# A change to a kernel

A Trainium2 kernel in raw Bass. Each change is traced through the code before it is run; then its result is given, and at the end why.

## The inputs

From the reference program:

~~~python
kernel_name = 'mk_xattn_seq_d1_seqx_r2_5eebc4'
~~~

The reference program's inputs, by name, type and shape:

~~~text
x: float32 [2, 2048, 512]
ctx_768: float32 [2, 77, 384]
mask_BxS2_if1: int32 [2, 77]
L0_xattn_Wq: float32 [512, 4096]
L0_xattn_Wk: float32 [384, 4096]
L0_xattn_Wv: float32 [384, 4096]
L0_xattn_Wo: float32 [4096, 512]
L0_xattn_gamma: float32 [512]
L0_xattn_beta: float32 [512]
~~~

## The kernel

This version passes the check below. Parts that the changes do not touch are left out, as marked.

~~~python
from contextlib import ExitStack
import concourse.bass as bass
from concourse import mybir
F32 = mybir.dt.float32
F32R = mybir.dt.float32r
I32 = mybir.dt.int32
ALU = mybir.AluOpType
ACT = mybir.ActivationFunctionType
AX_X = mybir.AxisListType.X
P = 128
BANK = 512
EPS = 1e-5
DMA_INC = 16
HALF_LOWEST = -3.0e38
PAD_FROM = 96
STRIP = 32
class Shapes:
    def __init__(self, x_tiles, ctx_t, w_proj, w_out, mask):
# ... lines 19 to 23 left out
        self.batches, self.keys = mask.shape
# ... lines 25 to 27 left out
        self.row = self.heads * self.keys
        self.half = self.row // 2
# ... lines 30 to 32 left out
        self.kept_half = self.kept_row // 2
        self.slot = self.keys + self.keys % 2
        self.main = P // self.batches
        self.rest = self.keys - self.main
        self.rest_toks = self.batches * self.rest
        self.rest_rows = self.heads * self.rest
        self.key_t = -(-self.row // P)
        self.per_batch = self.tiles // self.batches
        assert self.toks == self.batches * self.keys and self.half <= BANK and self.heads % 2 == 0
        assert 2 * self.toks <= BANK and self.model <= BANK and self.dim_t == self.model_t == 4
        assert 0 < self.rest_toks <= STRIP and self.rest_rows <= P and self.heads * self.main == (self.key_t - 1) * P
        assert self.batches == 2 and self.kept % 2 == 0 and self.heads // 2 * self.slot <= BANK
def build(nc, x_tiles, x_rows, ctx_t, wk, wq_t, wv, wo, mask, gamma, beta, out, turned):
# ... lines 46 to 52 stand in the diff
    FREE_VW = 3
    FULL_PROJ, FULL_OUT = 3, 2
    RESTS_OF_VECTOR = (USES - 1,)
    STRIPS = P // STRIP
    NPAIRS = T // 2
    A11, A12, A22, S1, S2, S3, S4 = range(7)
# ... lines 59 to 61 left out
    KT = s.model_t // 2
    T_ORDER = (T1, T3, T2, T4)
# ... lines 64 to 67 left out
    with ExitStack() as stack:
        def sb(name, shape, dt=F32):
            return stack.enter_context(nc.sbuf_tensor(name, shape, dt))
        def sem(name):
            return stack.enter_context(nc.semaphore(name))
# ... lines 73 to 87 left out
        with ExitStack() as late:
            def lt(name, shape, dt=F32):
                return late.enter_context(nc.sbuf_tensor(name, shape, dt))
            xo_lo0 = lt("xo_lo0", [P, 7, KT, P], F32R)
            x_sum = lt("x_sum", [P, 4, KT, P])
            xo_hi0 = lt("xo_hi0", [P, 7, KT, P], F32R)
            xo_lo1 = lt("xo_lo1", [P, 7, KT, P], F32R)
# ... lines 95 to 101 stand in the diff
        with ExitStack() as raw:
            w_proj_sb = [raw.enter_context(nc.sbuf_tensor(f"w_proj{n}", [P, s.dim_t, s.ctx_t, P], F32))
                         for n in range(W_RING)]
# ... lines 105 to 116 left out
        def vw_and_proj(name, n):
            with ExitStack() as early:
                early.enter_context(nc.sbuf_tensor(f"vw_first{n}", [P, FREE_VW, s.batches, s.model], F32R))
                w_proj_hi.append(early.enter_context(nc.sbuf_tensor(f"w_proj_hi{n}", [P, s.dim_t, s.ctx_t, P], F32R)))
            with ExitStack() as early:
                early.enter_context(nc.sbuf_tensor(f"vw_taken{n}", [P, FREE_VW, s.batches, s.model], F32R))
# ... lines 123 to 130 left out
        with ExitStack() as spare:
            first_keys = spare.enter_context(nc.sbuf_tensor("first_keys", [P, s.dim_t, s.toks], F32))
# ... lines 133 to 137 left out
        t_hi1 = sb("t_hi1", [P, 3, KT, s.kept_half], F32R)
        sb("gap13", [P, 3 * KT * (s.half - s.kept_half)])
        t_hi, t_lo = [t_hi0, t_hi1], [t_lo0, t_lo1]
# ... lines 141 to 148 stand in the diff
        inv_sums = sb("inv_sums", [P, H])
        stats = sb("stats", [P, 15])
        mean_var = [sb(f"mean_var{n}", [P, 2]) for n in range(2)]
        rstd0 = sb("rstd0", [P, 1])
        with ExitStack() as early:
            def et(name, shape, dt=F32):
                return early.enter_context(nc.sbuf_tensor(name, shape, dt))
# ... lines 156 to 159 left out
            v_rest = [et(f"v_rest{n}", [P, s.dim_t, STRIP]) for n in range(2)]
            ctx_turned = et("ctx_turned", [P, s.ctx_t, s.toks])
# ... lines 162 to 170 stand in the diff
        kv_full = [prob1[:, 0:s.kept_row].rearrange("p (m k) -> p m k", m=s.dim_t),
# ... lines 172 to 178 stand in the diff
        pairs = [stack.enter_context(nc.psum_tensor(f"pair{n}", [P, 2, 512], F32)) for n in range(4)]
        ps_scores = pairs[1::-1]
        bank_a = ps_scores[0][:, 0, :]
        ps_pt = pairs[2]
        pt_blocks = ps_pt[:, :, :].rearrange("p a n -> p (a n)")[:, 0:s.key_t * P]\
# ... lines 184 to 187 left out
        HALF_HEADS = s.heads // 2
        slots = [pair[:, :, 0:HALF_HEADS * s.slot].rearrange("p a (h k) -> p a h k", k=s.slot) for pair in ps_scores]
        (scores_a, scores_e), (kept_a, kept_e) = [[slots[0][:, n, :, 0:keys] for n in range(2)] for keys in (s.keys, s.kept)]
# ... lines 191 to 209 left out
        pe_pt, pe_out = sem("pe_pt"), sem("pe_out")
# ... lines 211 to 214 left out
        act_exp, act_pt_hi = sem("act_exp"), sem("act_pt_hi")
# ... lines 216 to 218 left out
        act_exp_a, act_seed, act_x_in = sem("act_exp_a"), sem("act_seed"), sem("act_x_in")
        dve_mask, dve_ctx_lo, dve_o_lo = sem("dve_mask"), sem("dve_ctx_lo"), sem("dve_o_lo")
        dve_kv_lo, dve_rest = sem("dve_kv_lo"), sem("dve_rest")
        dve_a_lo, dve_vw_lo = sem("dve_a_lo"), sem("dve_vw_lo")
        dve_max, dve_inv, dve_prob = sem("dve_max"), sem("dve_inv"), sem("dve_prob")
        dve_pt_lo, dve_resid, dve_stats, dve_mv = sem("dve_pt_lo"), sem("dve_resid"), sem("dve_stats"), sem("dve_mv")
        pool_eps, dve_t, dve_t_lo = sem("pool_eps"), sem("dve_t"), sem("dve_t_lo")
        dve_comb, dve_half_max = sem("dve_comb"), sem("dve_half_max")
        dve_rel, dve_first_keys, act_last_key = sem("dve_rel"), sem("dve_first_keys"), sem("act_last_key")
        dve_centred, dve_last = sem("dve_centred"), sem("dve_last")
        pool_const, pool_p_lo = sem("pool_const"), sem("pool_p_lo")
        pool_rstd, pool_out = sem("pool_rstd"), sem("pool_out")
        pool_sum, pool_xo_lo = sem("pool_sum"), sem("pool_xo_lo")
# ... lines 232 to 238 stand in the diff
        def apart(p):
            return p < APART
# ... lines 241 to 244 left out
        def keys_put(p):
            return 3 if apart(p) else 4 if batch_of(p) == 0 else 6
# ... lines 247 to 274 left out
        def head_cols(t, half, h):
            rows = t[:, 2 * half:2 * half + 2, :, h * s.kept:(h + 1) * s.kept]
            apart = s.kept_row + (place(h, 1) - h) * s.kept
# ... lines 278 to 282 left out
        def block_of(chunk, tile, half):
            cols = slice(half * KT * P, (half + 1) * KT * P)
            return xt_in[chunk % XT_RING][:, tile, cols].rearrange("p (k q) -> p k q", q=P)
# ... lines 286 to 309 left out
        def mains_of(t):
            return t.rearrange("p (j k) -> p j k", k=2 * s.keys)[:, :, s.rest:s.rest + P]
# ... lines 312 to 327 left out
        def xo_lo_done(p, n):
            return SPLITS * p + n
# ... lines 330 to 352 left out
        def steps_of(n):
            at = T_ORDER.index(n)
            return range(T_STEPS[T_ORDER[at - 1]] if at else 0, T_STEPS[n])
        def t_done(n, b):
# ... lines 357 to 371 stand in the diff
            return 2 * p // s.per_batch
        def new_batch(p):
            return 2 * p % s.per_batch == 0
# ... lines 375 to 377 left out
        def _(sp):
            xt_v = x_tiles.rearrange("t p k q -> p t (k q)")
            x_v = x_rows.rearrange("(t p) n -> p t n", p=P)
            def load_xt(c):
                if c < XT_RING:
                    sp.wait_ge(dve_first_keys, 2)
# ... lines 384 to 395 left out
            def load_w_proj(u):
                src = (wk, wv)[u // H][u % H]
# ... lines 398 to 407 left out
            def load_w_out(u):
                src = (wq_t, wo)[u // H][u % H]
                if u >= W_RING:
                    sp.wait_ge(pe_outp, 2 * (u - W_RING + 1))
                if u == 0:
                    for half in range(2):
                        sp.dma_start(half_cols(w_out_sb[0], half), half_cols(src, half)).then_inc(ld_third[half], DMA_INC)
                else:
                    sp.dma_start(w_out_sb[u % W_RING][:, :, :, :], src).then_inc(ld_w_out[u % W_RING], DMA_INC)
            def store(t):
                sp.wait_ge(pool_out, t + 1)
                if t == LAST - 1:
                    sp.wait_ge(dve_last, 1)
# ... lines 421 to 440 stand in the diff
                sp.dma_start(rest_rows[place(h, 0) * rest_of:(place(h, 0) + 1) * rest_of, :, :],
                             strip_sb[0:rest_of, :, :]).then_inc(ld_rest, DMA_INC)
                for n in range(2):
                    b = 1 - n
                    to = place(h + n, b) * rest_of
                    sp.dma_start(rest_rows[to:to + rest_of, b, :], strip_sb[rest_of:2 * rest_of, n, :])\
                      .then_inc(ld_rest, DMA_INC)
            sp.dma_start(ctx_sb[:, :, :], ctx_t).then_inc(ld_ctx, DMA_INC)
            load_w_proj(0)
            for u in range(USES):
# ... lines 451 to 457 left out
                if u == H:
                    sp.dma_start(gamma_sb[:, :], gamma.partition_broadcast(P)).then_inc(ld_gamma, DMA_INC)
                    sp.dma_start(beta_sb[:, :], beta.partition_broadcast(P)).then_inc(ld_beta, DMA_INC)
# ... lines 461 to 464 left out
            sp.wait_ge(pe_outp, 2 * USES)
# ... lines 466 to 468 left out
                load_xt(c)
            for p in range(2, NPAIRS):
# ... lines 471 to 482 stand in the diff
                    sp.wait_ge(dve_last, 2)
                    sp.dma_start(out[t * P:(t + 1) * P, 0:COLS], out_sb[t % OUT_RING][:, 0:COLS])\
                      .then_inc(stored[t % OUT_RING], DMA_INC)
                else:
                    store(t)
            for n in range(OUT_RING):
                sp.wait_ge(stored[n], DMA_INC * len(range(n, T, OUT_RING)))
            sp.wait_ge(stored_last, DMA_INC)
        @block.tensor
        def _(pe):
            def open_gaps_of_e():
                pe.wait_ge(dve_prob, T - 1)
# ... lines 495 to 621 left out
            def first_product(p):
# ... lines 623 to 625 left out
                pe.wait_ge(pool_xo_lo, xo_lo_done(p, 1))
                product(p, kept_a, A11, right(a_hi, b, 0, 0), right(a_lo, b, 0, 0), False)
# ... lines 628 to 634 stand in the diff
                    pe.wait_ge(dve_comb, sums_before(p))
                product(p, kept_b, S2, t_at(t_hi, a_hi, T2, b), t_at(t_lo, a_lo, T2, b), apart(p))
            def product_s1(p):
# ... lines 638 to 644 stand in the diff
            def first_products(p):
                first_product(p)
                if apart(p):
# ... lines 648 to 654 left out
                pe.wait_ge(act_a11, p + 1)
                product(p, kept_a, A12, right(a_hi, b, 1, 0), right(a_lo, b, 1, 0), False)
# ... lines 657 to 663 stand in the diff
                product_s4(p)
                product_on_b(p)
            def product_s4(p):
                b = batch_of(p)
                pe.wait_ge(dve_comb, sums_before(p) + (2 if apart(p) else 1))
                product(p, kept_d if apart(p) else kept_e, S4, right(a_hi, b, 1, 1), right(a_lo, b, 1, 1), apart(p))
            def product_on_b(p):
                b = batch_of(p)
                pe.wait_ge(pool_xo_lo, xo_lo_done(p, 4))
                pe.wait_ge(dve_comb, sums_before(p) + (3 if apart(p) else 2))
                product(p, kept_b, A22, t_at(t_hi, a_hi, T4, b), t_at(t_lo, a_lo, T4, b), False)
# ... lines 675 to 681 stand in the diff
                for j in range(s.key_t - 1):
                    pe.transpose(ps_pt[:, j // 4, (j % 4) * P:(j % 4 + 1) * P], mains_of(prob[i % 2][:, :])[:, j, :],
# ... lines 684 to 687 left out
                mm.then_inc(pe_pt, 1)
            def rows_of(j):
                return P if j < s.key_t - 1 else s.rest_rows
            def out_rows(i):
                b = i // s.per_batch
                on_x = x_first(i)
                pe.wait_ge(dve_pt_lo, i + 1)
# ... lines 695 to 757 left out
            for p in range(2, NPAIRS):
# ... lines 759 to 765 left out
                    last_products(p)
                else:
# ... lines 768 to 774 stand in the diff
                    transpose_prob(a - 1)
                out_rows(a - 2)
# ... lines 777 to 783 left out
        def _(act):
            for w, ld, to in ((wk[0], ld_first, w_proj_sb[0]), (wk[1], ld_second, w_proj_sb[1])):
                for m in range(0, s.dim_t, 2):
                    act.dma_start(tile_cols(to, m), tile_cols(w, m)).then_inc(ld[m], DMA_INC)
# ... lines 788 to 805 left out
            def round_kv(u):
                if u >= 2:
                    act.wait_ge(pe_outp, 2 * (u - 1))
                to = first_keys if u == 0 else kv_full[u] if whole_out(u) else kv_split(u)
# ... lines 810 to 838 left out
            def split_rest(b):
                if b == 0:
                    act.wait_ge(ld_rest, strips_moved(H // 2))
                    act.wait_ge(dve_t_lo, len(T_PARTS))
                act.activation(vw_hi[0:s.rest_rows, s.key_t - 1, b, :], rest_rows[0:s.rest_rows, b, :], ACT.Copy)\
                   .then_inc(act_vw_hi, 1)
            def last_keys(p):
                act.wait_ge(dve_mask, 1)
                at = batch_of(p) * s.keys + s.kept
# ... lines 848 to 859 left out
                for heads in places:
                    over = low if len(heads.shape) == 2 else low.unsqueeze(1)
                    act.activation(heads, over.to_broadcast(list(heads.shape)), ACT.Copy, scale=2.0)\
                       .then_inc(act_last_key, 1)
            def seed(p):
                if p == 0:
                    act.wait_ge(dve_t, s.batches * T_STEPS[T4])
                    act.wait_ge(dve_t_lo, t_no[T2, s.batches - 1])
                    act.wait_ge(dve_mask, 1)
                else:
                    act.wait_ge(act_exp_a, p)
                b = batch_of(p)
# ... lines 872 to 893 stand in the diff
            def exps_second(p):
                i = 2 * p + 1
                act.wait_ge(dve_max, i + 1)
                for h in range(H):
                    cols = slice(h * s.keys, (h + 1) * s.keys)
                    src = c2[:, cols] if apart(p) else scores_bd[:, h // HALF_HEADS, h % HALF_HEADS, :]
                    e = act.activation(prob[i % 2][:, cols], src, ACT.Exp,
                                       bias=neg_max[i % 2][:, h:h + 1], accum_out=sums[i % 2][:, h:h + 1])
                e.then_inc(act_exp, 1)
            def round_t(n, b):
                act.wait_ge(dve_t, t_done(n, b))
                act.activation(t_at(t_hi, a_hi, n, b), t_sum(n, b), ACT.Copy).then_inc(act_t_hi, 1)
            def round_blocks(p):
# ... lines 907 to 921 left out
            def round_first_sums(p):
                act.wait_ge(pool_sum, 4 * p + 2)
                act.activation(xo_hi[p % 2][:, S1:S2 + 1, :, :], x_sum[:, 0:2, :, :], ACT.Copy).then_inc(act_xo_hi, 1)
            def round_later_sums(p):
                act.wait_ge(pool_sum, 4 * p + 4)
                act.activation(xo_hi[p % 2][:, S3:S4 + 1, :, :], x_sum[:, 2:4, :, :], ACT.Copy).then_inc(act_xo_hi, 1)
            def copy_a11(p):
                act.wait_ge(pe_prod, PRODUCTS * p + 1)
                if p > APART:
                    act.wait_ge(act_exp, 2 * p)
                elif p == APART:
                    act.wait_ge(dve_comb, sums_before(p))
                elif p > 0:
                    act.wait_ge(dve_comb, sums_before(p - 1) + 1)
                act.activation(kept_heads(s1[:, :]) if apart(p) else kept_b, kept_a, ACT.Copy).then_inc(act_a11, 1)
            def copy_s1(p):
                act.wait_ge(pe_prod, s1_done(p))
# ... lines 939 to 955 stand in the diff
                act.wait_ge(pool_rstd, i + 1)
                act.wait_ge(dve_centred, i + 1)
                act.activation(c, c, ACT.Copy, scale=rstd[i % 2][:, 0:1]).then_inc(act_scaled, 1)
            def scale_first_half(i):
# ... lines 960 to 962 left out
                act.activation(c, c, ACT.Copy, scale=rstd[i % 2][:, 0:1]).then_inc(act_scaled, 1)
            def put_x(i):
                c = i // CHUNK
                act.wait_ge(ld_x[c % X_RING], use(c, X_RING))
                act.wait_ge(dve_centred, i - 1)
                act.activation(ps_out[:, i % 2, 0:s.model], x_in[c % X_RING][:, i % CHUNK, :], ACT.Copy).then_inc(act_x_in, 1)
# ... lines 969 to 1025 left out
            exps_first(1)
            split_rest(1)
            last_keys(2)
# ... lines 1029 to 1069 stand in the diff
            split_pt(T - 1)
            scale(T - 3)
            scale_first_half(T - 2)
            act.wait_ge(dve_last, 3)
            act.dma_start(out[LAST * P:T * P, COLS:s.model], out_sb[LAST % OUT_RING][:, COLS:s.model])\
               .then_inc(stored_last, DMA_INC)
        @block.vector
        def _(dve):
            def relate_ctx():
                dve.wait_ge(ld_ctx, DMA_INC)
                for b in range(s.batches):
                    keys = ctx_sb[:, :, b * s.keys:(b + 1) * s.keys]
# ... lines 1082 to 1089 left out
            def relate_first_keys():
                for half in range(2):
                    tiles = slice(2 * half, 2 * half + 2)
                    keys = by_batch(first_keys[:, tiles, :])
# ... lines 1094 to 1101 left out
            def split_w_out(u, halves=range(2)):
                to = w_out_lo[u % W_RING] if u < H else values_lo(u)
# ... lines 1104 to 1167 left out
            def combine_first(p):
                if apart(p):
                    add_u2(p)
                add_w2(p)
# ... lines 1172 to 1186 left out
            def combine_c22(p):
                dve.wait_ge(pe_prod, s3_done(p))
                if apart(p):
                    dve.wait_ge(dve_comb, sums_before(p) + 2)
                if p > 0:
                    dve.wait_ge(act_exp, 2 * p)
                if apart(p):
                    dve.tensor_tensor(kept_of(c2[:, s.half:s.row]), kept_b, kept_heads(w2), ALU.add).then_inc(dve_comb, 1)
                else:
                    dve.tensor_tensor(kept_d, kept_b, kept_heads(s1[:, :]), ALU.add).then_inc(dve_comb, 1)
# ... lines 1197 to 1200 left out
            def max_c11(p):
                a = 2 * p
                dve.wait_ge(pe_prod, c11_done(p))
                if p > 0:
                    dve.wait_ge(act_exp, a - 1)
                max_of(neg_max[a % 2][:, 0:HALF_HEADS], scores_a).then_inc(dve_half_max, 1)
            def combine_c12(p):
                if apart(p):
                    add_c12(p)
                max_c12(p)
# ... lines 1211 to 1223 left out
            def combine_c21(p):
                if apart(p):
                    add_c21(p)
                max_c2(p)
# ... lines 1228 to 1230 left out
            def max_c2(p):
                a = 2 * p
                to = neg_max[(a + 1) % 2][:, :]
# ... lines 1234 to 1239 left out
                dve.wait_ge(act_last_key, keys_put(p))
                if apart(p):
                    max_of(to, by_keys(c2[:, :])).then_inc(dve_max, 1)
                else:
                    max_of(to.rearrange("p (a h) -> p a h", a=2), scores_bd).then_inc(dve_max, 1)
# ... lines 1245 to 1250 stand in the diff
                dve.wait_ge(dve_inv, i + 1)
                scales = inv.rearrange("p (j n) -> p j n", n=2).unsqueeze(3)
                if i >= 2 and by_transfer(i - 2):
                    dve.wait_ge(dve_turn, turn_no(i - 2) + 1)
                elif i >= 2:
                    dve.wait_ge(pe_pt, pt_no(i - 2) + 1)
                dve.tensor_tensor(prob_rest[i % 2][:, 0:s.rest_rows].rearrange("p (j n k) -> p j n k", n=2, k=s.rest),
                                  ends_of(prob[i % 2][:, :], H // 2), scales.to_broadcast([P, H // 2, 2, s.rest]), ALU.mult)
                mains = mains_of(prob[i % 2][:, :]).rearrange("p j (n k) -> p j n k", n=2)
                dve.tensor_tensor(mains, mains, scales.to_broadcast([P, H // 2, 2, s.main]), ALU.mult)\
# ... lines 1261 to 1277 stand in the diff
                c = i // CHUNK
                dve.wait_ge(pe_out, i + 1)
                dve.wait_ge(ld_x[c % X_RING], use(c, X_RING))
                dve.wait_ge(dve_centred, i)
                y = ps_out[:, i % 2, 0:s.model]
                dve.tensor_tensor(y, ps_out[:, i % 2, 0:s.model], x_in[c % X_RING][:, i % CHUNK, :], ALU.add)\
                   .then_inc(dve_resid, 1)
# ... lines 1285 to 1287 left out
            def moments(i):
                y = ps_out[:, i % 2, 0:s.model]
                if x_first(i):
                    dve.wait_ge(pe_out, i + 1)
                    dve.wait_ge(dve_centred, i)
                else:
                    dve.wait_ge(dve_resid, x_behind(i + 1))
                if i == 0:
                    dve.wait_ge(pool_eps, 1)
                dve.bn_stats(stats[:, 6:12], y).then_inc(dve_stats, 1)
                dve.wait_ge(dve_stats, i + 1)
                aggregate(i, stats[:, 6:15])
# ... lines 1300 to 1303 left out
            def centre(i, y):
                mv = mean_var[i % 2]
                dve.wait_ge(dve_mv, i + 1)
                if i == 0:
                    dve.wait_ge(ld_gamma, DMA_INC)
                    dve.wait_ge(pool_rest, s.batches)
                if i >= 2:
                    dve.wait_ge(pool_out, i - 1)
                dve.scalar_tensor_tensor(out=centred[i % 2][:, :], in0=y, scalar=mv[:, 0:1], in1=gamma_sb[:, :],
                                         op0=ALU.subtract, op1=ALU.mult).then_inc(dve_centred, 1)
# ... lines 1314 to 1390 left out
            combine_first(1)
            max_c11(1)
# ... lines 1393 to 1399 stand in the diff
            split_pt(1)
            residual(0)
            moments(0)
            odd_bank, even_bank = ps_out[:, 1, 0:s.model], ps_out[:, 0, 0:s.model]
            for p in range(2, NPAIRS):
                a = 2 * p
                if p == 2:
# ... lines 1407 to 1415 left out
                    residual(a - 3)
                    moments(a - 3)
# ... lines 1418 to 1452 stand in the diff
            residual(T - 2)
            layer_norm(T - 2)
# ... lines 1455 to 1461 left out
        def _(pool):
# ... lines 1463 to 1470 left out
            def inverse_deviation(i):
                pool.wait_ge(dve_mv, i + 1)
                if i >= 2:
                    pool.wait_ge(act_scaled, i - 1)
                pool.tensor_tensor(rstd[i % 2][:, :], mean_var[i % 2][:, 1:2], minus_half[:, :], ALU.pow).then_inc(pool_rstd, 1)
            def shift(i):
                pool.wait_ge(act_scaled, i + 1)
                if i >= OUT_RING:
                    pool.wait_ge(stored[i % OUT_RING], DMA_INC * (i // OUT_RING))
                pool.tensor_tensor(out_sb[i % OUT_RING][:, :], centred[i % 2][:, :], beta_sb[:, :], ALU.add)\
                    .then_inc(pool_out, 1)
# ... lines 1482 to 1489 left out
            def first_block_sum(p):
                c = p
                a21, a22 = block_of(c, 1, 0), block_of(c, 1, 1)
                pool.wait_ge(ld_xt[c % XT_RING], use(c, XT_RING))
                if p == 0:
                    pool.wait_ge(pe_proj, 2 * (USES - 2))
                else:
                    pool.wait_ge(act_xo_hi, SPLITS * p)
# ... lines 1498 to 1512 stand in the diff
                    pool.wait_ge(pe_prod, PRODUCTS * (p - 1))
                elif p == 1:
# ... lines 1515 to 1518 left out
                src = xt_in[c % XT_RING][:, 0, :].rearrange("p (b k q) -> p b k q", b=2, q=P) if count == 2 \
                    else block_of(c, 1, 1).unsqueeze(1)
                blocks = slice(block, block + count)
                pool.tensor_tensor(xo_lo[p % 2][:, blocks, :, :], src, xo_hi[p % 2][:, blocks, :, :].bitcast(F32),
                                   ALU.subtract).then_inc(pool_xo_lo, 1)
            def split_sums(p, block, rounded):
                pool.wait_ge(act_xo_hi, SPLITS * p + rounded)
                blocks, at = slice(block, block + 2), block - S1
                pool.tensor_tensor(xo_lo[p % 2][:, blocks, :, :], x_sum[:, at:at + 2, :, :],
                                   xo_hi[p % 2][:, blocks, :, :].bitcast(F32), ALU.subtract).then_inc(pool_xo_lo, 1)
            def split_rest(b):
                pool.wait_ge(act_vw_hi, 2 * H + b + 1)
                pool.tensor_tensor(vw_lo[0:s.rest_rows, s.key_t - 1, b, :], rest_rows[0:s.rest_rows, b, :],
                                   vw_hi[0:s.rest_rows, s.key_t - 1, b, :].bitcast(F32), ALU.subtract)\
                    .then_inc(pool_rest, 1)
# ... lines 1534 to 1568 left out
            split_sums(0, S3, 4)
            split_block(0, A22, 1, 2)
# ... lines 1571 to 1594 stand in the diff
                    shift(i)
                elif i < LAST:
                    shift_first_half(i)
def kernel(x, ctx_768, mask_BxS2_if1, L0_xattn_Wq, L0_xattn_Wk, L0_xattn_Wv, L0_xattn_Wo, L0_xattn_gamma,
# ... lines 1599 to 1603 left out
    _, keys, ctx_width = ctx_768.shape
# ... lines 1605 to 1628 left out
    arrays = {name: np.ascontiguousarray(a) for name, a in arrays.items()}
    nc = bacc.Bacc("TRN2", target_bir_lowering=False, num_devices=1, dynamic_dma_scratch_size=1024)
# ... lines 1631 to 1637 stand in the diff
~~~

## The check

Each version is built for the chip and then run in the instruction-level simulator with its race detector on. The run must end, and the outputs must be finite and agree with the reference within bounds. A version can fail by a data race, a semaphore race, a deadlock, NaN or inf, wrong values, a read of memory that it has not written, or a refusal by the build. The simulator fills memory that was never written with NaN and refuses most reads of bytes that still belong to an earlier tile. The race detector takes semaphore waits and drains, with what follows from them, as order. Queue order serves between TensorE's matmuls and transposes, except in the row-tile case below; on another engine it does not order a compute instruction's write after an earlier compute instruction's read, whatever the distance. It also counts as data races, when nothing orders them, two engines on one PSUM bank and 32-partition quadrant, reads included; two matmuls from different row tiles of one tiling mode into one bank and quadrant; and two Pool instructions in which different Q7 cores both read or both write the same 16 partitions, the cores being counted from each operand's start partition. A wait on an engine's compute instruction covers its earlier compute instructions. Most reads of SBUF or PSUM bytes last written under another tensor's name are refused, padding included.

## Change 1, to the kernel above

~~~diff
--- before.py
+++ after.py
@@ -46,7 +46,8 @@
     s = Shapes(x_tiles, ctx_t, wk, wo, mask)
     T, H, USES = s.tiles, s.heads, 2 * s.heads
     W_RING, XT_RING, X_RING, OUT_RING = 3, 2, 3, 3
-    FIRST_TURNED, FIRST_ON_X = 3, 2
+    FIRST_TURNED, FIRST_ON_X = (6, 3), 2
+    EVEN_BY_TRANSFER = 4
     CHUNK = 2
     CHUNKS = T // CHUNK
     WARM_UP = 8
@@ -95,7 +96,7 @@
             lt("gap0", [P, 256])
             xo_hi1 = lt("xo_hi1", [P, 7, KT, P], F32R)
             lt("gap1", [P, 256])
-            blocks_t = lt("blocks_t", [P, STRIPS, s.key_t, STRIP])
+            blocks_odd = lt("blocks_odd", [P, STRIPS, s.key_t, STRIP])
             lt("gap3", [P, s.row + P - s.key_t * P])
             x_in = [lt(f"x_in{n}", [P, CHUNK, s.model]) for n in range(X_RING)]
             xo_hi, xo_lo = [xo_hi0, xo_hi1], [xo_lo0, xo_lo1]
@@ -141,8 +142,8 @@
         with ExitStack() as early:
             strip_sb = early.enter_context(nc.sbuf_tensor("strip_sb", [P, 2, s.model], F32))
         c12 = sb("c12", [P, s.half])
-        prob_rest = [sb("prob_rest0", [P, s.rest_rows]), sb("prob_rest1", [P, P])]
-        sb("gap2", [P, 288 - s.rest_rows - P])
+        prob_rest = [sb(f"prob_rest{n}", [P, P]) for n in range(2)]
+        sb("gap2", [P, 288 - 2 * P])
         prob1 = sb("prob1", [P, s.row])
         neg_max = [sb(f"neg_max{n}", [P, H]) for n in range(2)]
         sums = [sb(f"sums{n}", [P, H]) for n in range(2)]
@@ -162,9 +163,11 @@
             rest_rows = et("rest_rows", [P, s.batches, s.model])
             wo_lo_even = et("wo_lo_even", [P, s.model_t, s.dim_t, P], F32R)
             assert s.dim_t * s.model_t * P <= 2 * s.batches * s.model
-        c2 = sb("c2", [P, s.row])
-        u2_w2 = sb("u2_w2", [P, 2, s.kept_half])
-        sb("gap14", [P, 2 * (s.half - s.kept_half)])
+        with ExitStack() as early:
+            c2 = early.enter_context(nc.sbuf_tensor("c2", [P, s.row], F32))
+            u2_w2 = early.enter_context(nc.sbuf_tensor("u2_w2", [P, 2, s.kept_half], F32))
+        blocks_t = [sb("blocks_even", [P, STRIPS, s.key_t, STRIP]), blocks_odd]
+        prob_t_even = sb("prob_t_even", [P, STRIPS, s.key_t, STRIP])
         u2, w2 = u2_w2[:, 0, :], u2_w2[:, 1, :]
         prob = [sb("prob0", [P, s.row]), prob1]
         assert s.dim_t * s.kept_toks == s.kept_row
@@ -172,7 +175,7 @@
                    second_keys[:, :].rearrange("p (m k) -> p m k", m=s.dim_t)]
         pt_hi = [sb(f"pt_hi{n}", [P, s.key_t, P], F32R) for n in range(2)]
         pt_lo = [sb(f"pt_lo{n}", [P, s.key_t, P], F32R) for n in range(2)]
-        prob_t = sb("prob_t", [P, STRIPS, s.key_t, STRIP])
+        prob_t = [prob_t_even, sb("prob_t_odd", [P, STRIPS, s.key_t, STRIP])]
         centred = [sb(f"centred{n}", [P, s.model]) for n in range(2)]
         out_sb = [sb(f"out_sb{n}", [P, s.model]) for n in range(OUT_RING)]
         rstd = [rstd0, sb("rstd1", [P, 1])]
@@ -232,7 +235,8 @@
         pool_o_lo, pool_v_rest, pool_turned = sem("pool_o_lo"), sem("pool_v_rest"), sem("pool_turned")
         pool_rest = sem("pool_rest")
         dve_zero, dve_turn, act_turn = sem("dve_zero"), sem("dve_turn"), sem("act_turn")
-        kept_turn, ld_turn = sem("kept_turn"), sem("ld_turn")
+        kept_turn = [sem(f"kept_turn{n}") for n in range(2)]
+        ld_turn = [sem(f"ld_turn{n}") for n in range(2)]
         LAST = T - 1
         COLS = s.model // 2
         last_ae = ps_scores[0][:, :, 0:COLS]
@@ -357,15 +361,29 @@
             ahead = [part for part in T_PARTS if t_no[part] <= t_no[n, b]]
             return sum(len(steps_of(m)) for m, _ in ahead)
         def x_first(i):
-            return FIRST_ON_X <= i <= T - 4 and i % 2 == 0
+            return FIRST_ON_X <= i <= T - 4
         def x_ahead(i):
             return sum(x_first(j) for j in range(i))
         def x_behind(i):
             return i - x_ahead(i)
         def by_transfer(i):
-            return i % 2 == 1 and FIRST_TURNED <= i <= T - 4
+            return FIRST_TURNED[i % 2] <= i <= T - 4
         def turn_no(i):
-            return (i - FIRST_TURNED) // 2
+            return sum(by_transfer(j) for j in range(i))
+        def same_side_no(i):
+            return (i - FIRST_TURNED[i % 2]) // 2
+        def out_of_banks(i):
+            return by_transfer(i) and i % 2 == 1
+        def taken_no(i):
+            return sum(by_transfer(j) and not out_of_banks(j) for j in range(i))
+        def by_strips(t):
+            return t[:, :, :].rearrange("p t (a q) -> p t a q", q=STRIP)
+        def landed(i):
+            return prob_t[i % 2][:, :, :, :].rearrange("p a t q -> p t a q")
+        def bank_free(i):
+            return i - 1 if out_of_banks(i - 1) else i
+        def a22_early(p):
+            return p >= EVEN_BY_TRANSFER
         def pt_no(i):
             return sum(not by_transfer(j) for j in range(i))
         def batch_of(p):
@@ -421,20 +439,25 @@
                 sp.dma_start(out[t * P:(t + 1) * P, :], out_sb[t % OUT_RING][:, :])\
                   .then_inc(stored[t % OUT_RING], DMA_INC)
             def keep_blocks(i):
+                side = i % 2
                 sp.wait_ge(dve_turn, turn_no(i) + 1)
-                if i > FIRST_TURNED:
-                    sp.wait_ge(ld_turn, STRIPS * DMA_INC * turn_no(i))
-                sp.dma_start(turned.rearrange("g a j f -> (a j) g f"),
-                             blocks_t[:, :, :, :].rearrange("p g t q -> p g (t q)")).then_inc(kept_turn, DMA_INC)
+                if i > FIRST_TURNED[side]:
+                    sp.wait_ge(ld_turn[side], STRIPS * DMA_INC * same_side_no(i))
+                sp.dma_start(turned[side].rearrange("g a j f -> (a j) g f"),
+                             blocks_t[side][:, :, :, :].rearrange("p g t q -> p g (t q)"))\
+                  .then_inc(kept_turn[side], DMA_INC)
             def load_turned(i):
-                sp.wait_ge(kept_turn, DMA_INC * (turn_no(i) + 1))
-                if i == FIRST_TURNED:
+                side = i % 2
+                sp.wait_ge(kept_turn[side], DMA_INC * (same_side_no(i) + 1))
+                if i == FIRST_TURNED[side]:
                     sp.wait_ge(pool_rest, s.batches)
-                else:
-                    sp.wait_ge(act_turn, turn_no(i))
+                elif out_of_banks(i):
+                    sp.wait_ge(dve_pt_lo, i - 1)
+                else:
+                    sp.wait_ge(act_turn, taken_no(i - 2) + 1)
                 for g in range(STRIPS):
-                    sp.dma_start(prob_t[g * STRIP:(g + 1) * STRIP, :, :, :].rearrange("p a t q -> p a (t q)"),
-                                 turned[g].rearrange("a j f -> j a f")).then_inc(ld_turn, DMA_INC)
+                    sp.dma_start(prob_t[side][g * STRIP:(g + 1) * STRIP, :, :, :].rearrange("p a t q -> p a (t q)"),
+                                 turned[side, g].rearrange("a j f -> j a f")).then_inc(ld_turn[side], DMA_INC)
             def move_strips(pair):
                 h, rest_of = 2 * pair, s.rest
                 sp.wait_ge(act_strip, pair + 1)
@@ -471,12 +494,14 @@
                 a = 2 * p
                 if p + 2 < CHUNKS:
                     load_xt(p + 2)
-                if by_transfer(a - 1):
-                    keep_blocks(a - 1)
-                    load_turned(a - 1)
+                moved = [i for i in (a - 1, a) if by_transfer(i)]
+                for i in moved:
+                    keep_blocks(i)
+                for i in moved:
+                    load_turned(i)
+                store(a - 4)
                 if X_RING <= p + 1 < CHUNKS:
                     load_x(p + 1)
-                store(a - 4)
                 store(a - 3)
             for t in range(T - 4, T):
                 if t == LAST:
@@ -628,7 +653,7 @@
             def product_s2(p):
                 b = batch_of(p)
                 pe.wait_ge(act_xo_hi, SPLITS * p + 3)
-                pe.wait_ge(pool_xo_lo, xo_lo_done(p, 2))
+                pe.wait_ge(pool_xo_lo, xo_lo_done(p, 3 if a22_early(p) else 2))
                 if not apart(p):
                     pe.wait_ge(act_a11, p + 1)
                 elif p > 0:
@@ -638,7 +663,7 @@
                 b = batch_of(p)
                 if not apart(p):
                     pe.wait_ge(act_xo_hi, SPLITS * p + 3)
-                    pe.wait_ge(pool_xo_lo, xo_lo_done(p, 2))
+                    pe.wait_ge(pool_xo_lo, xo_lo_done(p, 3 if a22_early(p) else 2))
                     pe.wait_ge(dve_prob, 2 * p - 1)
                     pe.wait_ge(act_last_key, keys_put(p))
                 product(p, kept_d if apart(p) else kept_e, S1, t_at(t_hi, a_hi, T1, b), t_at(t_lo, a_lo, T1, b))
@@ -657,7 +682,7 @@
             def product_s3(p):
                 b = batch_of(p)
                 pe.wait_ge(act_xo_hi, SPLITS * p + 4)
-                pe.wait_ge(pool_xo_lo, xo_lo_done(p, 3))
+                pe.wait_ge(pool_xo_lo, xo_lo_done(p, 4 if a22_early(p) else 3))
                 pe.wait_ge(dve_comb, sums_before(p) + 1)
                 product(p, kept_b, S3, t_at(t_hi, a_hi, T3, b), t_at(t_lo, a_lo, T3, b), apart(p))
             def last_products(p):
@@ -675,7 +700,7 @@
             def transpose_prob(i):
                 pe.wait_ge(dve_prob, i + 1)
                 if i >= 1:
-                    pe.wait_ge(dve_pt_lo, i)
+                    pe.wait_ge(dve_pt_lo, bank_free(i))
                 else:
                     pe.wait_ge(dve_vw_lo, 2 * H)
                     pe.wait_ge(act_strip, H // 2)
@@ -768,7 +793,8 @@
                     product_on_a(p)
                     product_s3(p)
                     product_s4(p)
-                    transpose_prob(a - 2)
+                    if not by_transfer(a - 2):
+                        transpose_prob(a - 2)
                     product_on_b(p)
                     out_rows(a - 3)
                 if p == NPAIRS - 1:
@@ -872,22 +898,28 @@
                 low = mask_low[:, b * s.keys:(b + 1) * s.keys].unsqueeze(1).to_broadcast([P, HALF_HEADS, s.keys])
                 act.activation(scores_a, low, ACT.Copy, scale=2.0).then_inc(act_seed, 1)
             def exps_first(p):
+                exps_of_a(p)
+                if p + 1 < NPAIRS:
+                    seed(p + 1)
+                if p == 0:
+                    last_keys(0)
+                    round_later_sums(1)
+                elif p == 2:
+                    round_later_sums(p + 1)
+                exps_of_e(p)
+            def exps_of_a(p):
                 i = 2 * p
                 act.wait_ge(dve_half_max, p + 1)
-                for h in range(H):
-                    if h == H // 2:
-                        e.then_inc(act_exp_a, 1)
-                        if p + 1 < NPAIRS:
-                            seed(p + 1)
-                        if p == 0:
-                            last_keys(0)
-                            round_later_sums(1)
-                        elif 2 <= p < NPAIRS - 1:
-                            round_later_sums(p + 1)
-                        act.wait_ge(dve_max, i + 1)
+                for h in range(HALF_HEADS):
+                    e = act.activation(prob[i % 2][:, h * s.keys:(h + 1) * s.keys], scores_a[:, h, :], ACT.Exp,
+                                       bias=neg_max[i % 2][:, h:h + 1], accum_out=sums[i % 2][:, h:h + 1])
+                e.then_inc(act_exp_a, 1)
+            def exps_of_e(p):
+                i = 2 * p
+                act.wait_ge(dve_max, i + 1)
+                for h in range(HALF_HEADS, H):
                     at = h % HALF_HEADS * s.keys
-                    src = scores_a[:, h, :] if h < HALF_HEADS else c12[:, at:at + s.keys] if apart(p) \
-                        else scores_e[:, h - HALF_HEADS, :]
+                    src = c12[:, at:at + s.keys] if apart(p) else scores_e[:, h - HALF_HEADS, :]
                     e = act.activation(prob[i % 2][:, h * s.keys:(h + 1) * s.keys], src, ACT.Exp,
                                        bias=neg_max[i % 2][:, h:h + 1], accum_out=sums[i % 2][:, h:h + 1])
                 e.then_inc(act_exp, 1)
@@ -939,17 +971,21 @@
                 act.wait_ge(dve_comb, sums_before(p))
                 act.activation(kept_heads(s1[:, :]), kept_e, ACT.Copy).then_inc(act_s1, 1)
             def take_turned(i):
-                act.wait_ge(ld_turn, STRIPS * DMA_INC * (turn_no(i) + 1))
-                act.wait_ge(dve_pt_lo, i)
-                src = prob_t[:, :, :, :].rearrange("p a t q -> p t a q")
-                act.activation(pt_blocks.rearrange("p t (a q) -> p t a q", q=STRIP), src, ACT.Copy).then_inc(act_turn, 1)
+                act.wait_ge(ld_turn[i % 2], STRIPS * DMA_INC * (same_side_no(i) + 1))
+                act.wait_ge(dve_pt_lo, bank_free(i))
+                act.activation(pt_blocks.rearrange("p t (a q) -> p t a q", q=STRIP), landed(i), ACT.Copy)\
+                   .then_inc(act_turn, 1)
             def split_pt(i):
-                if by_transfer(i):
-                    act.wait_ge(act_turn, turn_no(i) + 1)
-                else:
-                    act.wait_ge(pe_pt, pt_no(i) + 1)
                 if i >= 2:
                     act.wait_ge(pe_out, i - 1)
+                if out_of_banks(i):
+                    act.wait_ge(ld_turn[i % 2], STRIPS * DMA_INC * (same_side_no(i) + 1))
+                    act.activation(by_strips(pt_hi[i % 2]), landed(i), ACT.Copy).then_inc(act_pt_hi, 1)
+                    return
+                if by_transfer(i):
+                    act.wait_ge(act_turn, taken_no(i) + 1)
+                else:
+                    act.wait_ge(pe_pt, pt_no(i) + 1)
                 act.activation(pt_hi[i % 2][:, :, :], pt_blocks, ACT.Copy).then_inc(act_pt_hi, 1)
             def scale(i):
                 c = centred[i % 2][:, :]
@@ -1029,41 +1065,43 @@
             copy_a11(2)
             split_pt(1)
             exps_second(1)
-            for p in range(2, NPAIRS):
+            copy_s1(2)
+            split_pt(2)
+            put_x(2)
+            round_blocks(3)
+            scale(0)
+            round_first_sums(3)
+            exps_first(2)
+            exps_second(2)
+            for p in range(3, NPAIRS):
                 a = 2 * p
-                if p > 2:
-                    copy_a11(p)
+                copy_a11(p)
                 copy_s1(p)
-                if p > 2:
+                if p == 3:
                     scale(a - 5)
-                if by_transfer(a - 3):
-                    take_turned(a - 3)
-                    split_pt(a - 3)
-                if p == 2:
-                    split_pt(a - 2)
-                    put_x(a - 2)
+                put_x(a - 3)
                 if p + 1 < NPAIRS:
                     round_blocks(p + 1)
+                split_pt(a - 3)
                 if p == 3:
+                    split_pt(a - 2)
+                put_x(a - 2)
+                exps_of_a(p)
+                if by_transfer(a - 2):
+                    take_turned(a - 2)
+                    split_pt(a - 2)
+                exps_of_e(p)
+                scale(a - 4)
+                if p + 1 < NPAIRS:
                     round_first_sums(p + 1)
-                    split_pt(a - 2)
-                    scale(a - 4)
-                    put_x(a - 2)
-                else:
-                    scale(a - 4)
-                    if p + 1 < NPAIRS:
-                        round_first_sums(p + 1)
-                if p > 3:
-                    put_x(a - 2)
-                    split_pt(a - 2)
-                exps_first(p)
-                if p == NPAIRS - 1:
+                    seed(p + 1)
+                    round_later_sums(p + 1)
+                else:
                     split_pt(a - 1)
                 exps_second(p)
-                if p > 2 and p + 1 == NPAIRS:
-                    scale(a - 3)
                 if p + 1 < NPAIRS and new_batch(p + 1):
                     last_keys(p + 1)
+                scale(a - 3)
             split_pt(T - 2)
             last_x()
             scale(T - 4)
@@ -1245,6 +1283,8 @@
             def normalise(i):
                 inv = beyond_e if inverse_on_e(i) else beyond_d
                 dve.wait_ge(act_exp, i + 1)
+                if i % s.per_batch == s.per_batch - 1 and i < LAST:
+                    dve.wait_ge(act_last_key, keys_put((i + 1) // 2))
                 if i > 0:
                     dve.wait_ge(dve_prob, i)
                 dve.reciprocal(inv, sums[i % 2][:, :]).then_inc(dve_inv, 1)
@@ -1261,17 +1301,21 @@
                    .then_inc(dve_prob, 1)
             def turn_blocks(i):
                 dve.wait_ge(dve_prob, i + 1)
-                if i == FIRST_TURNED:
-                    dve.wait_ge(dve_zero, 1)
-                else:
-                    dve.wait_ge(kept_turn, DMA_INC * turn_no(i))
-                to = blocks_t[:, :, :, :].rearrange("p g t q -> p t g q")
-                main = mains_of(prob[1][:, :]).rearrange("p t (g k) -> p t g k", k=STRIP)
+                if i == FIRST_TURNED[i % 2]:
+                    dve.wait_ge(dve_zero, 2)
+                else:
+                    dve.wait_ge(kept_turn[i % 2], DMA_INC * same_side_no(i))
+                to = blocks_t[i % 2][:, :, :, :].rearrange("p g t q -> p t g q")
+                main = mains_of(prob[i % 2][:, :]).rearrange("p t (g k) -> p t g k", k=STRIP)
                 dve.transpose(to[:, 0:s.key_t - 1, :, :], main)
-                dve.transpose(to[:, s.key_t - 1, :, :], prob_rest[1][:, :].rearrange("p (g k) -> p g k", k=STRIP))\
+                dve.transpose(to[:, s.key_t - 1, :, :], prob_rest[i % 2][:, :].rearrange("p (g k) -> p g k", k=STRIP))\
                    .then_inc(dve_turn, 1)
             def split_pt(i):
                 dve.wait_ge(act_pt_hi, i + 1)
+                if out_of_banks(i):
+                    dve.tensor_tensor(by_strips(pt_lo[i % 2]), landed(i), by_strips(pt_hi[i % 2]).bitcast(F32),
+                                      ALU.subtract).then_inc(dve_pt_lo, 1)
+                    return
                 dve.tensor_tensor(pt_lo[i % 2][:, :, :], pt_blocks, pt_hi[i % 2][:, :, :].bitcast(F32),
                                   ALU.subtract).then_inc(dve_pt_lo, 1)
             def residual(i):
@@ -1393,7 +1437,8 @@
             combine_c22(1)
             split_pt(0)
             normalise(1)
-            dve.memset(prob_rest[1][:, s.rest_rows:P], 0.0).then_inc(dve_zero, 1)
+            for n in range(2):
+                dve.memset(prob_rest[n][:, s.rest_rows:P], 0.0).then_inc(dve_zero, 1)
             combine_c12(1)
             combine_c21(1)
             normalise(2)
@@ -1418,35 +1463,46 @@
                     centre(a - 3, odd_bank)
                     normalise(a)
                     continue
+                if p == 3:
+                    combine_first(p)
+                    moments(a - 4)
+                    split_pt(a - 3)
+                    max_c11(p)
+                    combine_c22(p)
+                    centre(a - 4, even_bank)
+                    normalise(a - 1)
+                    turn_blocks(a - 1)
+                    split_pt(a - 2)
+                    combine_c12(p)
+                    combine_c21(p)
+                    normalise(a)
+                    turn_blocks(a)
+                    moments(a - 3)
+                    centre(a - 3, odd_bank)
+                    continue
+                moments(a - 4)
+                normalise(a - 1)
                 combine_first(p)
-                if p == 3:
-                    moments(a - 4)
-                split_pt(a - 3)
+                centre(a - 4, even_bank)
                 max_c11(p)
                 combine_c22(p)
-                if p == 3:
-                    centre(a - 4, even_bank)
-                normalise(a - 1)
+                split_pt(a - 3)
+                combine_c12(p)
                 if by_transfer(a - 1):
                     turn_blocks(a - 1)
+                combine_c21(p)
                 split_pt(a - 2)
-                combine_c12(p)
-                combine_c21(p)
-                if p == NPAIRS - 1:
-                    normalise(a)
-                residual(a - 3)
+                normalise(a)
+                if by_transfer(a):
+                    turn_blocks(a)
                 if p == NPAIRS - 1:
                     split_pt(a - 1)
                 moments(a - 3)
                 centre(a - 3, odd_bank)
-                if p == NPAIRS - 1:
-                    normalise(a + 1)
-                    moments(a - 2)
-                    split_pt(a)
-                else:
-                    normalise(a)
-                    moments(a - 2)
-                centre(a - 2, even_bank)
+            normalise(T - 1)
+            moments(T - 4)
+            split_pt(T - 2)
+            centre(T - 4, even_bank)
             residual(T - 3)
             layer_norm(T - 3)
             split_pt(T - 1)
@@ -1498,15 +1554,16 @@
                     pool.wait_ge(pool_xo_lo, xo_lo_done(p, 0))
                 pool.tensor_tensor(x_sum[:, 0, :, :], a21, a22, ALU.add).then_inc(pool_sum, 1)
             def later_block_sums(p):
-                c = p
-                a11, a12 = block_of(c, 0, 0), block_of(c, 0, 1)
-                a21 = block_of(c, 1, 0)
-                sum1, sum2, sum3, sum4 = [x_sum[:, n, :, :] for n in range(4)]
+                second_block_sum(p)
+                last_block_sums(p)
+            def second_block_sum(p):
                 pool.wait_ge(pool_sum, 4 * p + 1)
-                pool.tensor_tensor(sum2, sum1, a11, ALU.subtract).then_inc(pool_sum, 1)
-                pool.tensor_tensor(sum3, a11, a21, ALU.subtract).then_inc(pool_sum, 1)
+                pool.tensor_tensor(x_sum[:, 1, :, :], x_sum[:, 0, :, :], block_of(p, 0, 0), ALU.subtract).then_inc(pool_sum, 1)
+            def last_block_sums(p):
+                a11, a12, a21 = block_of(p, 0, 0), block_of(p, 0, 1), block_of(p, 1, 0)
+                pool.tensor_tensor(x_sum[:, 2, :, :], a11, a21, ALU.subtract).then_inc(pool_sum, 1)
                 pool.wait_ge(pool_sum, 4 * p + 2)
-                pool.tensor_tensor(sum4, a12, sum2, ALU.subtract).then_inc(pool_sum, 1)
+                pool.tensor_tensor(x_sum[:, 3, :, :], a12, x_sum[:, 1, :, :], ALU.subtract).then_inc(pool_sum, 1)
             def split_block(p, block, count, rounded):
                 c = p
                 if p >= 2:
@@ -1571,24 +1628,38 @@
             pool.wait_ge(ld_beta, DMA_INC)
             for p in range(NPAIRS):
                 a = 2 * p
-                if a >= 4:
-                    inverse_deviation(a - 4)
-                if p + 1 < NPAIRS:
+                if p + 1 < EVEN_BY_TRANSFER:
+                    if a >= 4:
+                        inverse_deviation(a - 4)
                     block_sums(p + 1)
                     if p == 1:
                         split_rest(0)
                     split_block(p + 1, A11, 2, 1)
                     split_sums(p + 1, S1, 3)
                     split_sums(p + 1, S3, 4)
-                if a >= 4:
-                    shift(a - 4)
-                    inverse_deviation(a - 3)
+                    if a >= 4:
+                        shift(a - 4)
+                        inverse_deviation(a - 3)
+                    split_block(p + 1, A22, 1, 2)
+                    if p == 1:
+                        split_rest(1)
+                    if a >= 4:
+                        shift(a - 3)
+                    continue
                 if p + 1 < NPAIRS:
+                    split_block(p + 1, A11, 2, 1)
+                    first_block_sum(p + 1)
+                    second_block_sum(p + 1)
                     split_block(p + 1, A22, 1, 2)
-                if p == 1:
-                    split_rest(1)
-                if a >= 4:
-                    shift(a - 3)
+                inverse_deviation(a - 4)
+                if p + 1 < NPAIRS:
+                    last_block_sums(p + 1)
+                    split_sums(p + 1, S1, 3)
+                shift(a - 4)
+                inverse_deviation(a - 3)
+                if p + 1 < NPAIRS:
+                    split_sums(p + 1, S3, 4)
+                shift(a - 3)
             for i in range(T - 4, T):
                 inverse_deviation(i)
                 if i < LAST - 1:
@@ -1631,7 +1702,7 @@
     aps = {n: nc.dram_tensor(n, a.shape, mybir.dt.from_np(a.dtype), kind="ExternalInput").ap()
            for n, a in arrays.items()}
     out = nc.dram_tensor("out", (batches * queries, model), F32, kind="ExternalOutput").ap()
-    turned = nc.dram_tensor("turned", (4, 4, 32, 160), F32, kind="Internal").ap()
+    turned = nc.dram_tensor("turned", (2, 4, 4, 32, 160), F32, kind="Internal").ap()
     build(nc, out=out, turned=turned, **aps)
     result = run_bass_kernel_spmd(nc, [arrays], core_ids=[0])
     return result.results[0]["out"].reshape(batches, queries, model)
~~~

### Trace

1. The diff, hunk by hunk.
 - Constants: `FIRST_TURNED = (6, 3)` and `EVEN_BY_TRANSFER = 4`.
 - SBUF: `blocks_t` becomes `blocks_odd` and `blocks_even`. Both `prob_rest` tensors are [P, P]. `c2` and `u2_w2` are freed, with `blocks_even` and `prob_t_even` placed over them. `prob_t` becomes a pair.
 - Semaphores: `kept_turn` and `ld_turn` become pairs.
 - Helpers: `x_first` now takes odd tiles. New ones are `same_side_no`, `out_of_banks`, `taken_no`, `by_strips`, `landed`, `bank_free` and `a22_early`.
 - SP: `keep_blocks` and `load_turned` work per side, and the store order changes.
 - PE: `pool_xo_lo` counts change, and even transposes are skipped.
 - ACT: `exps_first` is split, `split_pt` can read SBUF, and the loop is new.
 - DVE: `normalise` gains a wait, there are two memsets, and the loop is new.
 - Pool: the sums are split and the loop is reordered from p=3. `turned` gets a side dimension.

2. Numbers. `heads*main = (key_t-1)*P`, the 160-column `turned` and batches=2 fit heads 8, main 64, key_t 5. The trial values are keys 77 (row 616), T=32 and per_batch=16.

3. Overlay. `c2` (616 floats) and `u2_w2` (at most 616) lie under 2*640 = 1280 floats. Before, 1232 floats stood there, so `prob0` and what follows move by 48 floats. Can a live `c2` be overwritten? The first writer is `turn_blocks(6)` at DVE p=3, after `normalise(6)` waited for `act_exp` 7. `exps_second` of the apart pairs precedes that on ACT. The visible uses of `c2` and `w2` are under `apart(p)`; APART and `add_w2` are left out. `prob_t_even` is first written after `kept_turn[0]` 16, which follows `turn_blocks(6)`.

4. The 48-float shift also moves `pt_lo` and `centred` against `rest_rows`. The first `centre` and the first loads per side wait for `pool_rest`. Whether `pt_lo[1]` now touches `rest_rows` depends on left-out lines 156 to 159; the printed lines do not show it.

5. `prob_rest[0]` columns 104:128 are read by `turn_blocks(6)`. The memset writes them under that name, and `dve_zero` reaches 2 before the first turn on each side. Both blocks tensors are written whole (tiles 0 to 3, then 4). The four loads fill all 128 partitions of `prob_t[side]`.

6. Turn counts. DVE turns 5 and 6 at p=3, 7 and 8 at p=4, up to 27 and 28 at p=14. Tile 3 belongs to the p==2 part, left out. `turn_no` gives 3→0, 5→1, 6→2, 7→3, which matches. `keep_blocks(8)` waits for `ld_turn[0]` 64, four DMAs. `turn_blocks(8)` waits for `kept_turn[0]` 16. Every wait is for all DMAs issued so far on that side, so partial increments cannot meet it.

7. Reuse of `prob_t`. `load_turned(7)` waits for `dve_pt_lo` 6: DVE has finished tile 5, and ACT's read came before it. `load_turned(8)` waits for `act_turn` 1, which is `take_turned(6)`.

8. Banks of `ps_pt`. `transpose_prob(4)` waits for `bank_free(4)=3`, tile 2 being the last user since tile 3 stays out. `take_turned(6)` waits for 5 (tile 4), `take_turned(8)` for 7 (tile 6). `transpose_prob(29)` waits for 29, tile 28. `pt_no(29)` is 4, so the wait is 5, after the transposes of 0, 1, 2, 4 and 29.

9. Order of `split_pt`. ACT does 3,4 | 5,6 | ... | 27,28,29 | 30 | 31. DVE follows the same order. `pt_hi` is reused after `pe_out` i-1, and `pt_lo` inherits that through `act_pt_hi`. The SBUF form has legal operands: fp32 in, F32R out, both as [P,5,4,32] views.

10. Is `prob` overwritten too early? `exps_of_a(3)` writes `prob[0]`, and `split_pt(4)` before it waits for the PE transpose. `exps_of_a(4)` waits for `dve_half_max`, issued after `turn_blocks(6)`. `exps_second(4)` waits for the maximum in `combine_c21`, after `turn_blocks(7)`. In the last pair ACT's `split_pt(29)` precedes `exps_second(15)`.

11. Odd tiles on x. Puts run 2, 3, 4, ..., 28, in order. `put_x(5)` waits for `dve_centred` 4, so bank 1 is free after tile 3. The Trainium skill's PSUM page says a matmul without `first_mm` adds onto engine-written data only where `has_written` is set. Tile 1, not on x, wrote bank 1 by matmul before, so those bits are set. Residuals remain for 0, 1, 29 and 30; `x_behind(30)` is 3.

12. Pool counts. For p>=4 the splits go A11, A22, S1, S3. S1 and S2 are awaited with count 3, S3 and S4 with 4. `first_block_sum(4)` waits for `act_xo_hi` 16 and `pool_xo_lo` 16, so `x_sum` is free. `last_block_sums` waits for `4*p+2` before sum 4. `load_xt` waits are left out.

13. Deadlock at p=3? ACT needs transpose 4. PE reaches it after `product_s4`, which needs `combine_c22(3)`; that comes before DVE's `split_pt(4)`. Pool's `inverse_deviation(2)` needs `moments(2)`, early on DVE. `split_sums(4, S1)` needs `round_first_sums(4)`, after `scale(2)`, whose `pool_rstd` came earlier. No cycle.

14. Deadlock at p=4? `put_x(6)` needs `centre(4)`, which needs `combine_first(4)` and `pool_out` 3. ACT's `copy_a11(4)` and `copy_s1(4)` precede it, and `shift(2)` ran in Pool's p=3. `take_turned(6)` needs SP's p=3 loads, issued before `store(2)`. The last pair has `split_pt(28)` before `exps_of_e(15)`, then `normalise(30)`. It advances.

15. Bank collisions by the earlier `normalise(a-1)`. It formerly ran beside S4 on bank e, so its inverse fits `beyond_d`. PE does not write d in the later pairs. ACT's `exps_second` is covered by `act_exp`. At i=15 `last_keys(8)` could meet it, and the new wait for `keys_put(8)`=6 closes that. ACT raises it at the end of its p=7, needing nothing later from DVE. The late `seed(p+1)` follows `act_exp_a`.

16. Weighing. No printed line fails. The riskiest new access is the SP load into `prob_t_even` over `u2_w2`, closed by `sp.wait_ge(kept_turn[side], ...)` after `turn_blocks(6)`. The remaining doubt is the 48-float shift over unseen early tensors and the left-out p==2 lines. The forecast is a pass.

Verdict before the run: it passes the check (chance of passing: 75 in 100).

### Result

The version passed the check. It also gave the right result on a Trainium2 chip.

## Why change 1 passed

A near version failed with a data race:

~~~text
PsumBankConflict: PSUM bank conflict (core 0): DVE WRITE(pair0) and the earlier Activation WRITE(pair0) both use PSUM bank 1, partitions 0-31, and nothing orders them: the earlier instruction is Activation instruction #366 and engine DVE is only synchronized with Activation instructions through #364.
Prior Instruction I-3678 : ACT Activation out=[dt.float32@pair0_set+76:[[1024, 128], [512, 2], [78, 4]]] in=[dt.float32@mask_low_set+153:[[154, 128], [0, 2], [0, 4]], 0, 2, 0] func=ActivationFunctionType.Copy  update:S[act_last_key]++1
[cut]
~~~

From that version to this one:

~~~diff
--- before.py
+++ after.py
@@ -1284,4 +1284,6 @@
                 inv = beyond_e if inverse_on_e(i) else beyond_d
                 dve.wait_ge(act_exp, i + 1)
+                if i % s.per_batch == s.per_batch - 1 and i < LAST:
+                    dve.wait_ge(act_last_key, keys_put((i + 1) // 2))
                 if i > 0:
                     dve.wait_ge(dve_prob, i)
~~~

The easiest place to break was the move of `normalise(a - 1)` to the front of the DVE loop, before `combine_first(p)`. It writes `inv` into a spare part of a score bank. At the batch change, ACT's `last_keys(8)` writes the last key's column into the slots of pair0.

`last_keys(8)` stands after `exps_second(7)` on ACT, so `dve.wait_ge(act_exp, i + 1)` with i = 15 covers only the exponentials. In the near version nothing else that stood before DVE's write covered `last_keys(8)`. Its message names an ACT Copy from `mask_low` at +153 (77 + 76, the second batch) that updates `act_last_key`, while DVE is ordered only through ACT #364, not #366. The DVE write into pair0 bank 1 is likely the `reciprocal` into `beyond_d`.

The added `dve.wait_ge(act_last_key, keys_put((i + 1) // 2))` waits for 6 at i = 15 and orders the pair. In the kernel before the change, `normalise(a - 1)` came after `combine_c22(p)`. That follows PE's products, and PE's `product_s1` had already waited for `act_last_key`.

The deciding rule is the check's: two engines on one bank and quadrant need an order. The Trainium skill's PSUM page says such an overlap raises `PSUM_COLLISION` on trn2.

The trace in hindsight. The forecast was right. One link in step 13 is false: `product_s4` does not need `combine_c22(3)`. `product_s4` waits for `sums_before(p) + 1` (or `+ 2` when apart). `product_s3` waits for that first sum before the product that `combine_c22` awaits, and in the apart case `combine_c22` itself waits for `+ 2`, so both counts are reached earlier. It is `product_on_b`, after the transpose, that waits one count higher. The true dependency is weaker, so the step's finding of no cycle stands. Step 15 decided it: it named tile 15, `last_keys(8)`, `beyond_d` and the value 6, and the near version's message fits `last_keys(8)` and the second bank of pair0, while the added lines give tile 15 and the value 6. It also said that ACT raises the semaphore without needing anything later from DVE, so the wait adds no cycle. The closing step nevertheless named the `prob_t_even` load as the riskiest access, not this one. Steps 3 and 4 left the 48-float shift (1280 against 1232) open over unseen early tensors, and steps 3, 6 and 12 rested partly on left-out lines; the pass settles these for the simulator, and the chip run gave the right result.

To carry over. When an instruction that writes a spare part of a PSUM bank is moved earlier on its engine, check which waits it used to stand behind, and whether another engine writes that bank only on some trips, such as at a batch change.
